# A change to a kernel

A Trainium2 kernel in Tile for eight cores. Each change is traced through the code before it is run; then its result is given, and at the end why.

## The inputs

From the reference program:

~~~python
kernel_name = 'mk_conv_preact_d1_conv_nchw128_79d41f'
_drawn_inputs = setup_float32
def setup_float32(seed: int = 0):
    np.random.seed(seed)
    _w = jnp.asarray
    def _rec_inputs():
        import jax
        import jax.numpy as jnp
        _gk = jax.random.key(0)
        x = -8.268e-05 + 0.9999 * jax.random.normal(jax.random.fold_in(_gk, 1), (8, 128, 224, 224), jnp.float32)
        return x
    x = _rec_inputs()
    def _L0_conv_setup():
        import jax, jax.numpy as jnp
        import numpy as np
        WS = 7
        NUM_HEADS = 4
        key = jax.random.key(0)
        k1, k2, k3 = jax.random.split(key, 3)
        B, C, H, W = (8, 128, 224, 224)
        x = jax.random.normal(k1, (B, C, H, W), dtype=jnp.float32)
        w_qkv = jax.random.normal(k2, (3 * C, C), dtype=jnp.float32) * C ** (-0.5)
        w_proj = jax.random.normal(k3, (C, C), dtype=jnp.float32) * C ** (-0.5)
        return {'x': x, 'w_qkv': w_qkv, 'w_proj': w_proj}
    _L0_conv_all = _L0_conv_setup()
    _L0_conv_in = {k: v for k, v in _L0_conv_all.items() if k in ('w_qkv', 'w_proj', )}
    del _L0_conv_all
    return {
        "x": x,
        "L0_conv_w_qkv": _L0_conv_in["w_qkv"],
        "L0_conv_w_proj": _L0_conv_in["w_proj"],
    }
def setup_float32(seed=0):
    import zlib
    import numpy as np
    out = dict(_drawn_inputs(seed))
    spreads = {}
    factors = {}
    for name, (base, spread) in spreads.items():
        noise = np.random.default_rng([zlib.crc32(name.encode()), seed]).standard_normal(out[name].shape)
        drawn = base * np.exp(spread * noise) if base else spread * noise
        out[name] = jnp.asarray(drawn.astype(out[name].dtype))
    for name, factor in factors.items():
        out[name] = (out[name] * factor).astype(out[name].dtype)
    return out
def setup_inputs():
    return {k: jnp.asarray(v).astype(jnp.bfloat16) for k, v in setup_float32(0).items()}
~~~

## The kernel

This version passes the check below.

~~~python
import concourse.tile as tile
from concourse import mybir
from concourse.libnrt import PhysicalAddress, logical_to_physical_core_id
from concourse.kernels.custom_comms.operand import get_peer_info
from concourse.masks import make_identity
BF = mybir.dt.bfloat16
F32 = mybir.dt.float32
AF = mybir.ActivationFunctionType
ALU = mybir.AluOpType
AX = mybir.AxisListType
ET = mybir.EngineType
N_CORES = 8
WS = 7
NT = WS * WS
HEADS = 4
SCALE = 32.0 ** -0.5
EPS = 1e-5
SHIFT = 20.0
TINY = 1e-19
SAFE = 1e15
ARMS = 256
NSTG = 3
LOOK = 4
def input_shard_spec():
    return {"x": (None, None, ("core_a", "core_b", "hbm"), None)}
def kernel(tc, ins, outs):
    nc = tc.nc
    out = outs[0]
    x = ins["x"]
    w_qkv = ins["L0_conv_w_qkv"]
    w_proj = ins["L0_conv_w_proj"]
    B, C, HL, W = x.shape
    RPI = HL // WS
    WPR = W // WS
    TOK = WS * W
    UT = TOK // 2
    QT = TOK // 4
    UPI = 2 * RPI
    NU = B * UPI
    groups = [list(range(N_CORES))]
    pid = nc.sync.partition_id()
    nc.scalar.preload_act_table_set("natural_log_exp_and_others")
    with (
        tc.sbuf_pool(name="const", bufs=1) as cp,
        tc.sbuf_pool(name="xs", bufs=4) as xp,
        tc.sbuf_pool(name="stat", bufs=2) as stp,
        tc.sbuf_pool(name="w2", bufs=2) as w2,
        tc.sbuf_pool(name="w3", bufs=3) as w3,
        tc.sbuf_pool(name="w4", bufs=4) as w4,
        tc.psum_pool(name="pg", bufs=4) as psG,
    ):
        def load_x(b, after=None, pieces=1):
            t = xp.tile([128, HL * W], BF, name="xs")
            xv = x[b].rearrange("c h w -> c (h w)")
            n = HL * W // pieces
            for i in range(pieces):
                d = nc.sync.dma_start(out=t[:, i * n:(i + 1) * n], in_=xv[:, i * n:(i + 1) * n])
                if after is not None:
                    tc.add_manual_dep(d.ins, after.ins.name, mybir.DependencyInfo(mybir.DependencyClass.Sync, mybir.DependencyReason.DATA), reason="the statistics exchange goes first")
            return t
        strips = {0: load_x(0, pieces=4)}
        ident = cp.tile([128, 128], BF, name="ident")
        make_identity(nc, ident[:])
        negid = cp.tile([128, 128], BF, name="negid")
        nc.gpsimd.tensor_scalar(out=negid[:], in0=ident[:], scalar1=-1.0, scalar2=None, op0=ALU.mult)
        gg = cp.tile([128, 128], F32, name="gg")
        nc.gpsimd.memset(gg[:], 1.0 / 32.0)
        gv = gg[:].rearrange("p (g c) -> p g c", c=4)
        nc.gpsimd.affine_select(out=gv, in_=gv, pattern=[[-4, 32], [0, 4]], compare_op=ALU.is_ge, fill=0.0, base=0, channel_multiplier=1)
        nc.gpsimd.affine_select(out=gv, in_=gv, pattern=[[4, 32], [0, 4]], compare_op=ALU.is_ge, fill=0.0, base=3, channel_multiplier=-1)
        gg0 = cp.tile([128, 2, 128], F32, name="gg0")
        nc.gpsimd.tensor_scalar(out=gg0[:, 0, :], in0=gg[:], scalar1=0.75, scalar2=None, op0=ALU.mult)
        nc.gpsimd.tensor_scalar(out=gg0[:, 1, :], in0=gg[:], scalar1=1.0 / (HL * W), scalar2=None, op0=ALU.mult)
        ones = cp.tile([128, 1], F32, name="ones")
        nc.gpsimd.memset(ones[:], 1.0)
        shift = cp.tile([128, 1], F32, name="shift")
        nc.gpsimd.memset(shift[:], -SHIFT)
        tiny = cp.tile([128, 1], F32, name="tiny")
        nc.gpsimd.memset(tiny[:], TINY)
        epst = cp.tile([128, 1], F32, name="epst")
        nc.vector.memset(epst[:], EPS)
        wraw = cp.tile([128, 4, 128], BF, name="wraw")
        nc.sync.dma_start(out=wraw[:, 0:3, :], in_=w_qkv[:, :].rearrange("(t o) c -> o t c", t=3))
        nc.sync.dma_start(out=wraw[:, 3, :], in_=w_proj[:, :])
        wT = cp.tile([128, 4, 128], BF, name="wT")
        wps = psG.tile([128, 2, 512], F32, name="g")[:, 0, :]
        for i in range(4):
            nc.tensor.matmul(wps[:, i * 128:(i + 1) * 128], lhsT=wraw[:, i, :], rhs=ident[:], start=True, stop=True)
        nc.scalar.activation(wT[:].rearrange("p a b -> p (a b)"), wps, AF.Copy)
        xhs = [cp.tile([128, UT + 16], BF, name=f"xh{i}") for i in range(LOOK + 1)]
        kss = [cp.tile([128, UT + 16], BF, name=f"ks{i}") for i in range(3)]
        for padded in xhs + kss:
            nc.gpsimd.memset(padded[:, UT:UT + 16], 0.0)
        stg = [cp.tile([128, N_CORES - 1, TOK], BF, name=f"stg{i}") for i in range(NSTG)]
        everys = [cp.tile([128, N_CORES, 2], F32, name=f"every{b}") for b in range(B)]
        allf = cp.tile([128, N_CORES, 1], F32, name="allf")
        affine = {}
        bsts = {}
        NBN = 14
        BW = HL * W // NBN
        def stats_part(b, i0, i1):
            if b >= B:
                return
            if b not in bsts:
                bst = stp.tile([128, NBN, 6], F32, name="bst")
                bsts[b] = bst
            for i in range(i0, i1):
                nc.vector.bn_stats(bsts[b][:, i, :], strips[b][:, i * BW:(i + 1) * BW])
        def moments(bst):
            mv = stp.tile([128, 2], F32, name="mv")
            nc.vector.bn_aggr(mv[:], bst)
            s2 = stp.tile([128, 2], F32, name="s2")
            nc.vector.tensor_copy(s2[:, 0:1], mv[:, 0:1])
            nc.vector.scalar_tensor_tensor(out=s2[:, 1:2], in0=mv[:, 0:1], scalar=mv[:, 0:1], in1=mv[:, 1:2], op0=ALU.mult, op1=ALU.add)
            return s2
        def stats_first():
            t = strips[0]
            n = HL * W // 4
            bst = stp.tile([128, 12, 6], F32, name="bst0")
            acc = stp.tile([128, 2], F32, name="acc0")
            junk = stp.tile([128, n], BF, name="junk")
            for k, q in enumerate((0, 2, 3)):
                for i in range(4):
                    lo = q * n + i * (n // 4)
                    nc.vector.bn_stats(bst[:, k * 4 + i, :], t[:, lo:lo + n // 4])
            nc.scalar.activation(junk[:], t[:, n:2 * n], AF.Square, accum_out=acc[:, 1:2])
            nc.scalar.activation(junk[:], t[:, n:2 * n], AF.Copy, accum_out=acc[:, 0:1])
            s2 = moments(bst[:])
            gp = psG.tile([128, 2, 512], F32, name="g")[:, 0, :]
            nc.tensor.matmul(gp[:, 0:2], lhsT=gg0[:, 1, :], rhs=acc[:], start=True, stop=False)
            nc.tensor.matmul(gp[:, 0:2], lhsT=gg0[:, 0, :], rhs=s2[:], start=False, stop=True)
            mine = stp.tile([128, 2], F32, name="smine")
            nc.vector.tensor_copy(mine[:], gp[:, 0:2])
            bsts[0] = mine
        def stats_moments(b):
            if b < B:
                bsts[b] = moments(bsts[b][:])
        def stats_groups(b):
            if b >= B:
                return
            s2 = bsts[b]
            gp = psG.tile([128, 2, 512], F32, name="g")[:, 0, :]
            nc.tensor.matmul(gp[:, 0:2], lhsT=gg[:], rhs=s2[:], start=True, stop=True)
            bsts[b] = gp
        def stats_mine(b):
            if b >= B:
                return
            gp = bsts[b]
            mine = stp.tile([128, 2], F32, name="smine")
            nc.vector.tensor_copy(mine[:], gp[:, 0:2])
            bsts[b] = mine
        def stats_send(b):
            if b >= B:
                return
            mine = bsts[b]
            every = everys[b]
            inc = cc.remote_dma_broadcast_einops(every[:], mine[:], remote_sem=cc.sems[b], repeat="R p f -> S p R f")
            cc.wait_inc(cc.sems[b], inc, acquire=[every[:]])
            bsts[b] = every
            return cc.last_trigger
        def stats_sums(b):
            if b >= B:
                return
            every = bsts[b]
            tot = stp.tile([128, 2], F32, name="tot")
            nc.vector.tensor_reduce(out=tot[:], in_=every[:].rearrange("p r f -> p f r"), op=ALU.add, axis=AX.X)
            var = stp.tile([128, 1], F32, name="var")
            nc.vector.tensor_tensor(out=var[:], in0=tot[:, 0:1], in1=tot[:, 0:1], op=ALU.mult)
            nc.vector.tensor_tensor(out=var[:], in0=tot[:, 1:2], in1=var[:], op=ALU.subtract)
            nc.vector.tensor_scalar(out=var[:], in0=var[:], scalar1=0.0, scalar2=None, op0=ALU.max)
            bsts[b] = tot, var
        def stats_rstd(b):
            if b >= B:
                return
            var = bsts[b][1]
            sb = cp.tile([128, 2], F32, name=f"sb{b}")
            lnv = stp.tile([128, 1], F32, name="lnv")
            nc.scalar.activation(lnv[:], var[:], AF.Ln, bias=epst[:])
            nc.scalar.activation(sb[:, 0:1], lnv[:], AF.Exp, scale=-0.5)
            bsts[b] = bsts[b] + (sb,)
        def stats_bias(b):
            if b >= B:
                return
            tot, _, sb = bsts[b]
            nc.vector.scalar_tensor_tensor(out=sb[:, 1:2], in0=tot[:, 0:1], scalar=-1.0, in1=sb[:, 0:1], op0=ALU.mult, op1=ALU.mult)
            affine[b] = sb
        def stats_finish(b):
            stats_sums(b)
            stats_rstd(b)
            stats_bias(b)
        U = {}
        def where(t):
            b, q = divmod(t, UPI)
            r, u = divmod(q, 2)
            return b, r, u
        def unit_view(ap, r, u):
            return ap[:, r * TOK:(r + 1) * TOK].rearrange("p (i w j) -> p w i j", i=WS, j=WS)[:, u * (WPR // 2):(u + 1) * (WPR // 2), :, :]
        def norm(t, eng):
            if t >= NU:
                return
            b, r, u = where(t)
            sb = affine[b]
            xh = xhs[t % (LOOK + 1)]
            eng.tensor_scalar(out=xh[:, 0:UT].rearrange("p (w i j) -> p w i j", i=WS, j=WS), in0=unit_view(strips[b], r, u), scalar1=sb[:, 0:1], scalar2=sb[:, 1:2], op0=ALU.mult, op1=ALU.add)
            U[t] = {"xh": xh}
        def qk_tile(t, which):
            d = U[t]
            nm = ("qs", "ks")[which]
            tl = kss[t % 3] if which else w3.tile([128, UT], BF, name=nm)
            d[nm] = tl
            g = psG.tile([128, 2, 512], F32, name="g")
            for q in range(2):
                nc.tensor.matmul(g[:, q, 0:QT], lhsT=wT[:, which, :], rhs=d["xh"][:, q * QT:(q + 1) * QT], start=True, stop=True)
            return tl[:, 0:UT].rearrange("p (a b) -> p a b", a=2), g[:, :, 0:QT]
        def v_tile(t):
            d = U[t]
            d["vt"] = w4.tile([128, 8, 128], BF, name="vt")
            g = psG.tile([128, 2, 512], F32, name="g")
            for q in range(2):
                for p in range(4):
                    for j in range(2):
                        w0 = ((q * 4 + p) * 2 + j) * NT
                        nc.tensor.matmul(g[64 * j:64 * j + 64, q, p * 128:(p + 1) * 128], lhsT=d["xh"][:, w0:w0 + 64], rhs=wT[:, 2, :], start=True, stop=True)
            return d["vt"][:].rearrange("p (q a) b -> p q (a b)", q=2), g[:]
        flags = cp.tile([128, NU, 3], F32, name="flags")
        def ev_act(pair):
            nc.scalar.activation(pair[0], pair[1], AF.Copy)
        def ev_dve(pair):
            nc.vector.tensor_copy(pair[0], pair[1])
        def scores(t, hp, exact=False):
            d = U[t]
            S = psG.tile([128, 2, 512], F32, name="g")
            for p in range(8):
                for j in range(2):
                    w0 = (p * 2 + j) * NT
                    for hh in range(2):
                        h = 2 * hp + hh
                        nc.tensor.matmul(S[64 * j:64 * j + 64, hh, p * NT:(p + 1) * NT], lhsT=d["ks"][32 * h:32 * h + 32, w0:w0 + 64], rhs=d["qs"][32 * h:32 * h + 32, w0:w0 + NT], start=(p == 0 or not exact), stop=not exact, skip_group_check=exact)
            d["S%d" % hp] = S
        def shift_by_max(t):
            d = U[t]
            m2 = w2.tile([128, 2, QT], BF, name="m2")
            for hp in range(2):
                nc.vector.tensor_reduce(out=m2[:, hp, :], in_=d["S%d" % hp][:, :, 0:QT].rearrange("p h c -> p c h"), op=ALU.max, axis=AX.X)
            mx = w2.tile([128, QT], BF, name="mx")
            nc.vector.tensor_tensor(out=mx[:], in0=m2[:, 0, :], in1=m2[:, 1, :], op=ALU.max)
            for hp in range(2):
                for hh in range(2):
                    nc.tensor.matmul(d["S%d" % hp][:, hh, 0:QT], lhsT=negid[:], rhs=mx[:], start=False, stop=True, skip_group_check=True)
        def exp(t, hp, check=True):
            d = U[t]
            if hp == 0:
                d["e"] = w3.tile([128, HEADS, QT], BF, name="e")
            nc.scalar.activation(d["e"][:, 2 * hp:2 * hp + 2, :], d["S%d" % hp][:, :, 0:QT], AF.Exp, scale=SCALE, **(dict(bias=shift[:], accum_out=flags[:, t, hp:hp + 1]) if check else {}))
        def dsum(t):
            d = U[t]
            D = psG.tile([128, 2, 512], F32, name="g")
            for h in range(HEADS):
                nc.tensor.matmul(D[:, 0, 0:QT], lhsT=ident[:], rhs=d["e"][:, h, :], start=(h == 0), stop=(h == HEADS - 1))
            d["D"] = D
        def recip(t, check=True):
            d = U[t]
            ld = w2.tile([128, QT], F32, name="ld")
            nc.scalar.activation(ld[:], d["D"][:, 0, 0:QT], AF.Ln, bias=tiny[:])
            rr = w2.tile([128, QT], BF, name="rr")
            nc.scalar.activation(rr[:], ld[:], AF.Exp, scale=-1.0, **(dict(accum_out=flags[:, t, 2:3]) if check else {}))
            d["rr"] = rr
            d["ld"] = ld
        def amul(t):
            d = U[t]
            a = w2.tile([128, HEADS, QT], BF, name="a")
            nc.vector.tensor_tensor(out=a[:], in0=d["e"][:], in1=d["rr"][:, None, :].to_broadcast([128, HEADS, QT]), op=ALU.mult)
            d["a"] = a
        def av(t):
            d = U[t]
            g = psG.tile([128, 2, 512], F32, name="g")
            for p in range(8):
                for h in range(HEADS):
                    for j in range(2):
                        nc.tensor.matmul(g[32 * h:32 * h + 32, j, p * NT:(p + 1) * NT], lhsT=d["vt"][64 * j:64 * j + NT, p, 32 * h:32 * h + 32], rhs=d["a"][64 * j:64 * j + NT, h, p * NT:(p + 1) * NT], start=True, stop=True, tile_position=(64 * j, 32 * h))
            d["av"] = g
        def oevac(t):
            d = U[t]
            o = w2.tile([128, 2, QT], BF, name="o")
            nc.scalar.activation(o[:], d["av"][:, :, 0:QT], AF.Copy)
            d["o"] = o
        def outp(t):
            b, r, u = where(t)
            d = U[t]
            if u == 0:
                d["mine"] = w3.tile([128, TOK], BF, name="mine")
            mine = d["mine"] if u == 0 else U[t - 1]["mine"]
            g = psG.tile([128, 2, 512], F32, name="g")
            for j in range(2):
                nc.tensor.matmul(g[:, j, 0:QT], lhsT=wT[:, 3, :], rhs=d["o"][:, j, :], start=True, stop=True)
            d["pp"] = g, mine
        def outadd(t):
            b, r, u = where(t)
            g, mine = U[t]["pp"]
            for j in range(2):
                mv = unit_view(mine, 0, u)[:, j::2, :, :]
                xv = unit_view(strips[b], r, u)[:, j::2, :, :]
                nc.vector.tensor_tensor(out=mv, in0=g[:, j, 0:QT].rearrange("p (w i j) -> p w i j", i=WS, j=WS), in1=xv, op=ALU.add)
        def peers(arm):
            rk = arm.logical % N_CORES
            base = arm.logical - rk
            return rk, [PhysicalAddress.from_phys(logical_to_physical_core_id(base + q, arm.node_id_4), node_id=arm.node_id_4) for q in range(N_CORES)]
        stores = {}
        counts = {"free": 0}
        def store(i):
            b, r = divmod(i, RPI)
            with tc.If(pid == 0):
                nc.sync.dma_start(out=out[b, :, r * WS:(r + 1) * WS, :].rearrange("c i w -> c (i w)"), in_=U[2 * i]["mine"][:])
                nc.sync.dma_start(
                    out=out[b].rearrange("c (k h) w -> c k (h w)", k=N_CORES)[:, 1:, r * TOK:(r + 1) * TOK],
                    in_=stg[i % NSTG][:],
                )
        def ship(i):
            mine = U[2 * i]["mine"]
            st = stg[i % NSTG]
            recv = cc.sems[B + 1 + i % NSTG]
            go = cc.sems[B + 1 + NSTG + i % NSTG]
            for arm in tc.SwitchCoreId([ET.Pool], n=ARMS):
                rk, at = peers(arm)
                me = arm.pa
                if rk == 0:
                    inc = sum(get_peer_info(at[q], me).peer_dma_mask.bit_count() for q in range(1, N_CORES))
                    cc.wait_inc(recv, inc, acquire=[st[:]])
                else:
                    if i >= NSTG:
                        cc.wait_inc(go, 1, acquire_for_writing=[], block_collective=True)
                    z = at[0]
                    cc.remote_dma(st[:, rk - 1, :], mine[:], remote_sem=recv, pid=z.pnc, routing_id=z.rid, dma_engine_mask=get_peer_info(me, z).peer_dma_mask)
            store(i)
        def release(i):
            if i < 0 or i + NSTG >= B * RPI:
                return
            st = stg[i % NSTG]
            go = cc.sems[B + 1 + NSTG + i % NSTG]
            done = cc.sems[B + 1 + 2 * NSTG]
            for arm in tc.SwitchCoreId([ET.Pool], n=ARMS):
                rk, at = peers(arm)
                if rk == 0:
                    for q in range(1, N_CORES):
                        mask = get_peer_info(arm.pa, at[q]).peer_dma_mask
                        cc.remote_sem_update(go, pid=at[q].pnc, routing_id=at[q].rid, dma_engine_mask=mask & -mask, release=[st[:]], local_sem=done)
            counts["free"] += N_CORES - 1
        def settle():
            done = cc.sems[B + 1 + 2 * NSTG]
            for arm in tc.SwitchCoreId([ET.Pool], n=ARMS):
                if arm.logical % N_CORES == 0:
                    cc.wait_inc(done, counts["free"], block_collective=True)
        def ship_alone(i):
            b, r = divmod(i, RPI)
            mine = U[2 * i]["mine"]
            st = stg[i % NSTG]
            with tc.collective(replica_groups=groups, shared_outs=[st[:]], sems=1, alternate_barrier_sems=True) as cc:
                (recv,) = cc.sems
                for arm in tc.SwitchCoreId([ET.Pool], n=ARMS):
                    rk, at = peers(arm)
                    me = arm.pa
                    if rk == 0:
                        inc = sum(get_peer_info(at[q], me).peer_dma_mask.bit_count() for q in range(1, N_CORES))
                        cc.wait_entry_barrier(synchronizes=[st[:]])
                        cc.wait_inc(recv, inc, acquire=[st[:]])
                    else:
                        z = at[0]
                        cc.remote_dma(st[:, rk - 1, :], mine[:], remote_sem=recv, pid=z.pnc, routing_id=z.rid, dma_engine_mask=get_peer_info(me, z).peer_dma_mask)
            store(i)
        def flags_local():
            worst = stp.tile([128, 1], F32, name="worst")
            nc.vector.tensor_reduce(out=worst[:], in_=flags[:].rearrange("p a b -> p (a b)"), op=ALU.max, axis=AX.X)
            fine = stp.tile([128, 1], F32, name="fine")
            nc.vector.tensor_scalar(out=fine[:], in0=worst[:], scalar1=SAFE, scalar2=None, op0=ALU.is_le)
            return fine
        def flags_send(fine):
            inc = cc.remote_dma_broadcast_einops(allf[:], fine[:], remote_sem=cc.sems[B], repeat="R p f -> S p R f")
            cc.wait_inc(cc.sems[B], inc, acquire=[allf[:]])
        def flags_count(allf):
            low = stp.tile([128, 1], F32, name="low")
            nc.vector.tensor_reduce(out=low[:], in_=allf[:].rearrange("p r f -> p f r"), op=ALU.min, axis=AX.X)
            cnt = psG.tile([128, 2, 512], F32, name="g")
            nc.tensor.matmul(cnt[0:1, 0, 0:1], lhsT=ones[:], rhs=low[:], start=True, stop=True)
            good = stp.tile([1, 1], mybir.dt.int32, name="good")
            nc.vector.tensor_copy(good[:], cnt[0:1, 0, 0:1])
            _, vals = nc.values_load_multi_w_load_instructions(good[0:1, 0:1], min_val=0, max_val=128, skip_runtime_bounds_check_because="a count of 128 partitions")
            return vals[0]
        parts = {}
        def plan(m, first, counts):
            i = 0
            for k, n in enumerate(counts):
                if n and m < B:
                    parts.setdefault(first + k, []).append((m, i, i + n))
                i += n
        plan(1, 0, (5, 5, 4))
        plan(2, 3, (3, 3, 4, 4))
        for m in range(3, B):
            plan(m, UPI * (m - 3) + 7, (2, 2, 2, 2, 1, 2, 3))
        with tc.collective(replica_groups=groups, shared_outs=[t[:] for t in everys + stg + [allf]], sems=B + 2 + 2 * NSTG) as cc, tc.manual_schedule():
            stats_first()
            trig = stats_send(0)
            for b in range(1, min(B, 3)):
                strips[b] = load_x(b, after=trig)
            stats_finish(0)
            norm(0, nc.vector)
            norm(1, nc.vector)
            for t in range(2, LOOK):
                norm(t, nc.gpsimd)
            for t in range(2):
                ev_act(qk_tile(t, 0))
                ev_dve(qk_tile(t, 1))
                ev_act(v_tile(t))
                if t == 0:
                    scores(0, 0)
                    scores(0, 1)
            for t in range(NU + 2):
                b, q8 = divmod(t, UPI)
                cur = t < NU
                pre = t + 2 < NU
                pv = 0 <= t - 1 < NU
                pp = 0 <= t - 2 < NU
                if q8 == 2 and cur and b + 3 < B:
                    strips[b + 3] = load_x(b + 3)
                if t == NU:
                    fine = flags_local()
                if cur:
                    exp(t, 0)
                    exp(t, 1)
                if pv:
                    amul(t - 1)
                for m, i0, i1 in parts.get(t, ()):
                    stats_part(m, i0, i1)
                    if i1 == NBN:
                        stats_moments(m)
                if q8 == 3 and cur:
                    stats_sums(b + 1)
                if pre:
                    ve = v_tile(t + 2)
                    ev_act(qk_tile(t + 2, 0))
                if pp:
                    outp(t - 2)
                    outadd(t - 2)
                if cur:
                    dsum(t)
                for m, i0, i1 in parts.get(t, ()):
                    if i1 == NBN:
                        stats_groups(m)
                if pre:
                    ev_act((ve[0][:, 0, :], ve[1][:, 0, :]))
                    ev_dve((ve[0][:, 1, :], ve[1][:, 1, :]))
                    ev_dve(qk_tile(t + 2, 1))
                if cur:
                    recip(t)
                if q8 == 3 and cur:
                    stats_rstd(b + 1)
                if t + 1 < NU:
                    scores(t + 1, 0)
                if pv:
                    av(t - 1)
                if t + 1 < NU:
                    scores(t + 1, 1)
                if pv:
                    oevac(t - 1)
                if q8 == 3 and cur:
                    stats_bias(b + 1)
                for n in range(max(U) + 1, min(t + LOOK + 1, NU)):
                    if n // UPI in affine:
                        norm(n, nc.gpsimd)
                for m, i0, i1 in parts.get(t, ()):
                    if i1 == NBN:
                        stats_mine(m)
                        stats_send(m)
                if t == NU:
                    flags_send(fine)
                if t >= 2 and (t - 2) % 2 == 1:
                    ship((t - 2) // 2)
                if t >= 2 and (t - 2) % 2 == 0:
                    release((t - 2) // 2 - 2)
            settle()
        good = flags_count(allf)
        with tc.If(good < 128):
            for t in range(NU):
                if t % UPI == 0:
                    strips[t // UPI] = load_x(t // UPI)
                norm(t, nc.vector)
                ev_act(qk_tile(t, 0))
                ev_dve(qk_tile(t, 1))
                ev_act(v_tile(t))
                for hp in range(2):
                    scores(t, hp, exact=True)
                shift_by_max(t)
                for hp in range(2):
                    exp(t, hp, check=False)
                dsum(t)
                recip(t, check=False)
                amul(t)
                av(t)
                oevac(t)
                outp(t)
                outadd(t)
                if t % 2 == 1:
                    ship_alone(t // 2)
~~~

## The check

Each version is built for the chip and then run in the instruction-level simulator with its race detector on. The run must end, and the outputs must be finite and agree with the reference within bounds. A version can fail by a data race, a semaphore race, a deadlock, NaN or inf, wrong values, a read of memory that it has not written, or a refusal by the build. The simulator fills memory that was never written with NaN and refuses most reads of bytes that still belong to an earlier tile. Tile gives a tile its slot at its first write; tiles of one tag take their slots in the order in which the code first writes them, while other ready work may be reordered; a deadlock over slots is found when the kernel is built.

## Change 1, to the kernel above

~~~diff
--- before.py
+++ after.py
@@ -1,3 +1,4 @@
+import math
 import concourse.tile as tile
 from concourse import mybir
 from concourse.libnrt import PhysicalAddress, logical_to_physical_core_id
@@ -16,10 +17,12 @@
 SCALE = 32.0 ** -0.5
 EPS = 1e-5
 SHIFT = 20.0
-TINY = 1e-19
-SAFE = 1e15
+LIFT = 12.0
+TINY = 2.0 ** -64
+SAFE = 36.0
 ARMS = 256
 NSTG = 3
+NX = 6
 LOOK = 4
 def input_shard_spec():
     return {"x": (None, None, ("core_a", "core_b", "hbm"), None)}
@@ -42,11 +45,11 @@
     nc.scalar.preload_act_table_set("natural_log_exp_and_others")
     with (
         tc.sbuf_pool(name="const", bufs=1) as cp,
-        tc.sbuf_pool(name="xs", bufs=4) as xp,
+        tc.sbuf_pool(name="xs", bufs=NX) as xp,
         tc.sbuf_pool(name="stat", bufs=2) as stp,
         tc.sbuf_pool(name="w2", bufs=2) as w2,
+        tc.sbuf_pool(name="w1", bufs=1) as w1,
         tc.sbuf_pool(name="w3", bufs=3) as w3,
-        tc.sbuf_pool(name="w4", bufs=4) as w4,
         tc.psum_pool(name="pg", bufs=4) as psG,
     ):
         def load_x(b, after=None, pieces=1):
@@ -77,6 +80,8 @@
         nc.gpsimd.memset(shift[:], -SHIFT)
         tiny = cp.tile([128, 1], F32, name="tiny")
         nc.gpsimd.memset(tiny[:], TINY)
+        lift = cp.tile([128, 1], F32, name="lift")
+        nc.gpsimd.memset(lift[:], LIFT)
         epst = cp.tile([128, 1], F32, name="epst")
         nc.vector.memset(epst[:], EPS)
         wraw = cp.tile([128, 4, 128], BF, name="wraw")
@@ -88,7 +93,7 @@
             nc.tensor.matmul(wps[:, i * 128:(i + 1) * 128], lhsT=wraw[:, i, :], rhs=ident[:], start=True, stop=True)
         nc.scalar.activation(wT[:].rearrange("p a b -> p (a b)"), wps, AF.Copy)
         xhs = [cp.tile([128, UT + 16], BF, name=f"xh{i}") for i in range(LOOK + 1)]
-        kss = [cp.tile([128, UT + 16], BF, name=f"ks{i}") for i in range(3)]
+        kss = [cp.tile([128, UT + 16], BF, name=f"ks{i}") for i in range(2)]
         for padded in xhs + kss:
             nc.gpsimd.memset(padded[:, UT:UT + 16], 0.0)
         stg = [cp.tile([128, N_CORES - 1, TOK], BF, name=f"stg{i}") for i in range(NSTG)]
@@ -118,7 +123,7 @@
             n = HL * W // 4
             bst = stp.tile([128, 12, 6], F32, name="bst0")
             acc = stp.tile([128, 2], F32, name="acc0")
-            junk = stp.tile([128, n], BF, name="junk")
+            junk = w3.tile([128, TOK], BF, name="mine")
             for k, q in enumerate((0, 2, 3)):
                 for i in range(4):
                     lo = q * n + i * (n // 4)
@@ -206,7 +211,7 @@
         def qk_tile(t, which):
             d = U[t]
             nm = ("qs", "ks")[which]
-            tl = kss[t % 3] if which else w3.tile([128, UT], BF, name=nm)
+            tl = kss[t % 2] if which else w2.tile([128, UT], BF, name=nm)
             d[nm] = tl
             g = psG.tile([128, 2, 512], F32, name="g")
             for q in range(2):
@@ -214,7 +219,7 @@
             return tl[:, 0:UT].rearrange("p (a b) -> p a b", a=2), g[:, :, 0:QT]
         def v_tile(t):
             d = U[t]
-            d["vt"] = w4.tile([128, 8, 128], BF, name="vt")
+            d["vt"] = w3.tile([128, 8, 128], BF, name="vt")
             g = psG.tile([128, 2, 512], F32, name="g")
             for q in range(2):
                 for p in range(4):
@@ -222,7 +227,7 @@
                         w0 = ((q * 4 + p) * 2 + j) * NT
                         nc.tensor.matmul(g[64 * j:64 * j + 64, q, p * 128:(p + 1) * 128], lhsT=d["xh"][:, w0:w0 + 64], rhs=wT[:, 2, :], start=True, stop=True)
             return d["vt"][:].rearrange("p (q a) b -> p q (a b)", q=2), g[:]
-        flags = cp.tile([128, NU, 3], F32, name="flags")
+        flags = cp.tile([128, B], F32, name="flags")
         def ev_act(pair):
             nc.scalar.activation(pair[0], pair[1], AF.Copy)
         def ev_dve(pair):
@@ -239,10 +244,10 @@
             d["S%d" % hp] = S
         def shift_by_max(t):
             d = U[t]
-            m2 = w2.tile([128, 2, QT], BF, name="m2")
+            m2 = w2.tile([128, 2, QT], BF, name="o")
             for hp in range(2):
                 nc.vector.tensor_reduce(out=m2[:, hp, :], in_=d["S%d" % hp][:, :, 0:QT].rearrange("p h c -> p c h"), op=ALU.max, axis=AX.X)
-            mx = w2.tile([128, QT], BF, name="mx")
+            mx = w1.tile([128, QT], BF, name="rr")
             nc.vector.tensor_tensor(out=mx[:], in0=m2[:, 0, :], in1=m2[:, 1, :], op=ALU.max)
             for hp in range(2):
                 for hh in range(2):
@@ -250,8 +255,8 @@
         def exp(t, hp, check=True):
             d = U[t]
             if hp == 0:
-                d["e"] = w3.tile([128, HEADS, QT], BF, name="e")
-            nc.scalar.activation(d["e"][:, 2 * hp:2 * hp + 2, :], d["S%d" % hp][:, :, 0:QT], AF.Exp, scale=SCALE, **(dict(bias=shift[:], accum_out=flags[:, t, hp:hp + 1]) if check else {}))
+                d["e"] = w2.tile([128, HEADS, QT], BF, name="e")
+            nc.scalar.activation(d["e"][:, 2 * hp:2 * hp + 2, :], d["S%d" % hp][:, :, 0:QT], AF.Exp, scale=SCALE, **(dict(bias=shift[:]) if check else {}))
         def dsum(t):
             d = U[t]
             D = psG.tile([128, 2, 512], F32, name="g")
@@ -261,9 +266,19 @@
         def recip(t, check=True):
             d = U[t]
             ld = w2.tile([128, QT], F32, name="ld")
-            nc.scalar.activation(ld[:], d["D"][:, 0, 0:QT], AF.Ln, bias=tiny[:])
-            rr = w2.tile([128, QT], BF, name="rr")
-            nc.scalar.activation(rr[:], ld[:], AF.Exp, scale=-1.0, **(dict(accum_out=flags[:, t, 2:3]) if check else {}))
+            nc.scalar.activation(ld[:], d["D"][:, 0, 0:QT], AF.Ln, bias=tiny[:], scale=math.exp(LIFT))
+            rr = w1.tile([128, QT], BF, name="rr")
+            nc.scalar.activation(rr[:], ld[:], AF.Exp, scale=-1.0, bias=lift[:])
+            if check:
+                b, q8 = divmod(t, UPI)
+                if q8 == 0:
+                    d["far"] = w1.tile([128, QT], F32, name="far")
+                    nc.gpsimd.tensor_tensor(out=d["far"][:], in0=ld[:], in1=ld[:], op=ALU.mult)
+                else:
+                    d["far"] = U[t - 1]["far"]
+                    sq = w1.tile([128, QT], F32, name="sq")
+                    nc.gpsimd.tensor_tensor(out=sq[:], in0=ld[:], in1=ld[:], op=ALU.mult)
+                    nc.gpsimd.tensor_tensor(out=d["far"][:], in0=d["far"][:], in1=sq[:], op=ALU.add)
             d["rr"] = rr
             d["ld"] = ld
         def amul(t):
@@ -367,11 +382,13 @@
                         z = at[0]
                         cc.remote_dma(st[:, rk - 1, :], mine[:], remote_sem=recv, pid=z.pnc, routing_id=z.rid, dma_engine_mask=get_peer_info(me, z).peer_dma_mask)
             store(i)
+        def flags_image(b):
+            nc.vector.tensor_reduce(out=flags[:, b:b + 1], in_=U[UPI * b + UPI - 1]["far"][:], op=ALU.max, axis=AX.X)
         def flags_local():
             worst = stp.tile([128, 1], F32, name="worst")
-            nc.vector.tensor_reduce(out=worst[:], in_=flags[:].rearrange("p a b -> p (a b)"), op=ALU.max, axis=AX.X)
+            nc.vector.tensor_reduce(out=worst[:], in_=flags[:], op=ALU.max, axis=AX.X)
             fine = stp.tile([128, 1], F32, name="fine")
-            nc.vector.tensor_scalar(out=fine[:], in0=worst[:], scalar1=SAFE, scalar2=None, op0=ALU.is_le)
+            nc.vector.tensor_scalar(out=fine[:], in0=worst[:], scalar1=SAFE * SAFE, scalar2=None, op0=ALU.is_le)
             return fine
         def flags_send(fine):
             inc = cc.remote_dma_broadcast_einops(allf[:], fine[:], remote_sem=cc.sems[B], repeat="R p f -> S p R f")
@@ -399,7 +416,7 @@
         with tc.collective(replica_groups=groups, shared_outs=[t[:] for t in everys + stg + [allf]], sems=B + 2 + 2 * NSTG) as cc, tc.manual_schedule():
             stats_first()
             trig = stats_send(0)
-            for b in range(1, min(B, 3)):
+            for b in range(1, min(B, NX)):
                 strips[b] = load_x(b, after=trig)
             stats_finish(0)
             norm(0, nc.vector)
@@ -419,10 +436,8 @@
                 pre = t + 2 < NU
                 pv = 0 <= t - 1 < NU
                 pp = 0 <= t - 2 < NU
-                if q8 == 2 and cur and b + 3 < B:
-                    strips[b + 3] = load_x(b + 3)
-                if t == NU:
-                    fine = flags_local()
+                if q8 == 2 and cur and b > 0 and b + NX - 1 < B:
+                    strips[b + NX - 1] = load_x(b + NX - 1)
                 if cur:
                     exp(t, 0)
                     exp(t, 1)
@@ -434,6 +449,10 @@
                         stats_moments(m)
                 if q8 == 3 and cur:
                     stats_sums(b + 1)
+                if q8 == 0 and b > 0:
+                    flags_image(b - 1)
+                if t == NU:
+                    fine = flags_local()
                 if pre:
                     ve = v_tile(t + 2)
                     ev_act(qk_tile(t + 2, 0))
~~~

### Trace

1. Hunks in order.
   - Constants: `LIFT`, new `TINY`/`SAFE`, `NX = 6`, `import math`.
   - Pools: `xs` 4→6, new `w1` (bufs 1), `w4` removed.
   - `lift` tile added. `kss` 3→2 tiles.
   - `junk` moves to tag `mine` of `w3`.
   - `qs` w3→w2, index `t % 2` for `ks`, `vt` w4→w3.
   - `flags` becomes [128, 8]. `m2` takes tag `o`, `mx` takes tag `rr` of `w1`.
   - `e` w3→w2, and its accumulators are dropped.
   - `recip` gets scale, bias and Pool sums `far`/`sq`. `flags_image` is added.
   - Strip loads change to `NX`. `flags_local` moves down.

2. Sizes: W = 224, HL = 28, TOK = 1568, UT = 784, QT = 392, UPI = 8, NU = 64. Per-partition SBUF bytes:
   - xs: 6 × 12544 = 75264.
   - const: about 82144, of which `stg` is 65856, `xhs` 8000, `kss` 3200.
   - stat: about 2 × 992 = 1984.
   - w2: (qs 1568 + o 1568 + ld 1568 + e 3136 + a 3136) × 2 = 21952.
   - w1: 800 + 1568 + 1568 = 3936.
   - w3: (vt 2048 + mine 3136) × 3 = 15552.

   The sum is about 200832, against roughly 208 KiB = 212992 usable by the Trainium skill's SBUF page. About 12 KB is left, so space closes.

3. Strips. `for b in range(1, min(B, NX))` loads 1 to 5, so six slots are full. The first later load is `b = 1`, t = 10, strip 6 into the slot of strip 0. Strip 0 is last read by `outadd(7)` in trip 9, before trip 10. Strip 7 at t = 18 follows `outadd(15)` in trip 17. Statistics for 6 begin at t = 31. Both loads are in time.

4. Code order inside trip t, needed for every shrunken tag: `exp(t)` writes e; `amul(t-1)`; `v_tile(t+2)` matmuls and qs(t+2) evacuation; `outp/outadd(t-2)`; `dsum(t)`; vt(t+2) evacuated by `ev_act((ve[0][:, 0, :], ...` and `ev_dve`; ks(t+2); `recip(t)`; `scores(t+1, 0)`; `av(t-1)`; `scores(t+1, 1)`; `oevac(t-1)`.

5. Tag e with two slots: e(t) needs the slot of e(t-2), last read by `amul(t-2)` in trip t-1. Tag qs with two: qs(t+2) follows `scores(t, 1)`, which ran in trip t-1 (for t = 0, in the prologue). `kss[t % 2]` has the same spacing, and the 16 pad columns are still memset for both tiles. rr with one slot: rr(t) in step `recip(t)` comes after `amul(t-1)` of the same trip. All four fit.

6. Tag vt with three slots. The write of vt(t+2) stands before `av(t-1)`, which reads `d["vt"][64 * j:64 * j + NT, ...]` of unit t-1. At that write vt(t-1), vt(t), vt(t+1) are all still to be read, so four slots are needed. Before the change `w4` had exactly four.
   - Prologue: vt(0), vt(1). Trip 0: vt(2) takes the third slot; there is no `av` (pv is false).
   - Trip 1: vt(3) needs the slot of vt(0). `av(0)` appears later in the same trip.

   Question: can the Tensor queue still reach `av(0)` while the evacuation of vt(3) waits?

7. PSUM tag `g` has four slots. On entry to trip 1 S0(1) and S1(1) are read by `exp(1)` and freed. Then, in order of first write: v(3), q(3), D(1), k(3), S0(2), av(0).
   - q(3) is freed by its `ev_act`, which precedes the blocked one on the Scalar engine. Its slot can serve S0(2).
   - v(3) is held: its evacuation is the blocked instruction.
   - D(1) is freed by the `Ln` in `recip(1)`, behind the blocked Scalar copy.
   - k(3) is freed by `ev_dve`, behind the Vector half of the vt(3) copy, which writes the same slotless tile.
   - S0(2) is freed by `exp(2)` in the next trip.

   So v(3), D(1), k(3), S0(2) hold all four slots and `av(0)` has none. `av(0)` waits for `g`, the vt(3) copy waits for `av(0)`, and the `g` slots wait for the copies. The ring closes if each engine keeps code order, as `tc.manual_schedule()` around this loop indicates.

8. Could reordering open the ring? If the k(3) copy or the `Ln` could overtake the blocked copies, a `g` slot would come free and `av(0)` would run. What `manual_schedule` does inside is not printed; its name and the hand-placed order point to kept order. That is the only doubt on this finding.

9. Range test. D = sum over four heads of exp(s·SCALE − 20), with scaled scores near unit spread, so ln D is about −18. With scale e^12, `ld` is about −6, its square near 36 to 40. Eight units per image give about 300, against 36² = 1296. Zero-padded key rows give about −6.6, also safe. The flag stays fine and the fallback is not taken.

10. The reciprocal: exp(−ld + 12) = e^12/(e^12·D) = 1/D. In the exact path D is near 1 to 4 and the identity holds too. `lift` is memset before use.

11. New Pool operations: `far` and `sq` are fp32 in SBUF, with no PSUM operand. `far` is first written at q8 == 0 and read by `flags_image(b-1)` at t = 8b, before `recip(8b)` rewrites the single slot. At t = 64 `flags_image(7)` precedes `flags_local`, so all eight columns of `flags` are written. These accesses close.

12. `junk` on tag `mine`: [128, 1568] equals n = 6272/4 = 1568. It is released after two Scalar writes, well before the fourth `mine`. In the fallback, m2 and o alternate over two slots, and mx is read by the `negid` matmuls before rr is written. Nothing stops there.

13. Weighing: the only fault found is vt's three slots against a four-unit lifetime, met in trip 1 on every core while the kernel is built. Races, values and space show nothing earlier. The forecast is a slot deadlock found by the build, with the residual doubt that the scheduler may let ready copies overtake.

Verdict before the run: it deadlocks (chance of passing: 22 in 100).

### Result

The version deadlocked.

~~~text
concourse.bass_interp.DeadlockException: Deadlock detected!
Tile vt_491 (needed by I-519, InstActivation from kernel.py::232) is waiting for a slot of tag 'vt' (without tag= or offset=, a tile's tag is its name) of pool 'w3' (bufs=3); all of that tag's slots are held by vt_252, vt_346, vt_374.
Tile g_565 (needed by I-566, InstMatmult from kernel.py::295) is waiting for a slot of tag 'g' (without tag= or offset=, a tile's tag is its name) of pool 'pg' (bufs=4); all of that tag's slots are held by g_492, g_514, g_521, g_532.
If the tiles on a line above must be live at the same time, raise bufs= for their tag or give some of them another tag.
Core 0, ins I-520, InstTensorCopy from kernel.py::234 deadlocked waiting for instruction I-519, InstActivation from kernel.py::232 to complete in instruction I-520
Core 0, ins I-524, InstTensorCopy from kernel.py::234 deadlocked waiting for instruction I-520, InstTensorCopy from kernel.py::234 to start in instruction I-524
Core 0, ins I-526, InstActivation from kernel.py::269 deadlocked waiting for instruction I-519, InstActivation from kernel.py::232 to start in instruction I-526
Core 0, ins I-528, InstActivation from kernel.py::271 deadlocked waiting for instruction I-526, InstActivation from kernel.py::269 to complete in instruction I-528
Core 0, ins I-530, InstTensorTensor from kernel.py::280 deadlocked waiting for instruction I-526, InstActivation from kernel.py::269 to complete in instruction I-530
Core 0, ins I-531, InstTensorTensor from kernel.py::281 deadlocked waiting for instruction I-530, InstTensorTensor from kernel.py::280 to complete in instruction I-531
Core 0, ins I-567, InstMatmult from kernel.py::295 deadlocked waiting for instruction I-566, InstMatmult from kernel.py::295 to start in instruction I-567
Core 0, ins I-568, InstMatmult from kernel.py::295 deadlocked waiting for instruction I-567, InstMatmult from kernel.py::295 to start in instruction I-568
[cut]
~~~

## Trying a fix

Steps 6 and 7 found this fault: `vt_491` is vt(3), the three `vt` slots of `w3` hold units 0 to 2, and `g_565` is the tile of `av(0)`, with all four `g` slots held. A repair needs four `vt` slots.

~~~diff
--- before.py
+++ after.py
@@ -51,4 +51,5 @@
         tc.sbuf_pool(name="w1", bufs=1) as w1,
         tc.sbuf_pool(name="w3", bufs=3) as w3,
+        tc.sbuf_pool(name="w4", bufs=4) as w4,
         tc.psum_pool(name="pg", bufs=4) as psG,
     ):
@@ -220,5 +221,5 @@
         def v_tile(t):
             d = U[t]
-            d["vt"] = w3.tile([128, 8, 128], BF, name="vt")
+            d["vt"] = w4.tile([128, 8, 128], BF, name="vt")
             g = psG.tile([128, 2, 512], F32, name="g")
             for q in range(2):
~~~

With four slots, vt(t+2) takes the slot of vt(t-2), whose reader `av(t-2)` ran one trip earlier, so no copy waits for a later `av`. One more slot costs 2048 bytes: about 202880 of about 208 KiB. The tags `e`, `qs`, `ks`, `rr` and `far` each have their last reader before the rewrite. The residual risk is a hidden fault in the new Pool sums, whose reads of `ld` now hold the `Ln` two trips later, or in the range test's values. Chance of passing: 88 in 100.

The patched version passed the check.

The run confirms that four `vt` slots let the build order the loop and that outputs agree; the patched version was not run on a chip. It does not show whether the fallback was taken. The patch cures the fault for the check, adding no order. It gives up the cut of `vt` to three slots, 2048 bytes per partition. "A repair needs four `vt` slots" was too strict: with both `vt` copies moved below `av(t - 1)`, three slots suffice by the count; this is untested.

## Why change 1 failed

The rule is the check's own: a new tile waits at its first write until a slot of its tag is free. With as many slots as units are live at that write in code order, the new one included, the write waits for no later reader; a unit whose last reader stands later in the same trip counts. With fewer slots the write waits for that reader, and the build deadlocks if the reader in turn waits for work held behind the write, as `av(0)` does here for its `g` slot. Before the change, `w4` with four buffers gave `vt` exactly that count.

On a chip. The build stops while the instructions are being ordered, so no program exists and nothing reaches a chip.

The trace in hindsight. The forecast was right for the right cause; steps 6 and 7 decided it. Recounted, these numbers hold: the SBUF sum of 200832 bytes (with its 82144 for constants taken as given), two slots against two live units for tag `e`, 6272/4 = 1568 for `junk`, and the flag limit 36² = 1296.

The result settles step 8's doubt: the later copies and the `Ln` did wait in code order. Step 8 itself rested on unprinted behaviour of `manual_schedule`.

Step 9's value range is an estimate from the input's spread. The patched version passed with agreeing outputs, but the exact path computes the same function, so the pass alone does not show that the flag stayed fine.

To carry over. When a change lowers the slot count of a rotating tag in a software-pipelined loop, count the units live at the new tile's first write by code order, including those whose last reader stands later in the same trip. If there are fewer slots than that, check whether that reader can still run while the write waits: its place on its engine, its inputs and its own output's slot must not depend on the waiting write or on work kept behind it.
